# A change to a kernel

A Trainium2 kernel in Tile. Each change is traced through the code before it is run; then its result is given, and at the end why.

## The inputs

From the reference program:

~~~python
kernel_name = 'mk_seq_postln_d1_jaxref_r4_b56138'
_drawn_inputs = setup_inputs
def setup_inputs(seed: int=0):
    np.random.seed(seed)
    _w = jnp.asarray
    def _L0_attn_setup():
        import jax, jax.numpy as jnp
        import numpy as np
        import math
        D_MODEL = 512
        NUM_HEADS = 16
        HEAD_DIM = D_MODEL // NUM_HEADS
        key = jax.random.key(seed)
        k_x, k_wqkv, k_bqkv, k_wo, k_bo = jax.random.split(key, 5)
        B, S = (2, 512)
        scale = 1.0 / math.sqrt(D_MODEL)
        return {'x': jax.random.normal(k_x, (B, S, D_MODEL), dtype=jnp.float32), 'w_qkv': jax.random.normal(k_wqkv, (3 * D_MODEL, D_MODEL), dtype=jnp.float32) * scale, 'b_qkv': jax.random.normal(k_bqkv, (3 * D_MODEL,), dtype=jnp.float32) * 0.01, 'w_out': jax.random.normal(k_wo, (D_MODEL, D_MODEL), dtype=jnp.float32) * scale, 'b_out': jax.random.normal(k_bo, (D_MODEL,), dtype=jnp.float32) * 0.01}
    _L0_attn_in = _L0_attn_setup()
    def _L0_ffn_setup():
        import jax, jax.numpy as jnp
        import numpy as np
        ZERO_POINT = 128.0
        def _dequant(wq, scale):
            return (wq.astype(jnp.float32) - ZERO_POINT) * scale[:, None]
        key = jax.random.key(seed)
        ks = jax.random.split(key, 7)
        H, I = (512, 2048)
        B, S = (2, 512)
        hidden_state = jax.random.normal(ks[0], (B, S, H), dtype=jnp.float32)
        gate_w = jax.random.randint(ks[1], (I, H), 0, 64, dtype=jnp.int32)
        up_w = jax.random.randint(ks[2], (I, H), 0, 64, dtype=jnp.int32)
        down_w = jax.random.randint(ks[3], (H, I), 0, 64, dtype=jnp.int32)
        gate_scale = jax.random.uniform(ks[4], (I,), dtype=jnp.float32) * 0.02
        up_scale = jax.random.uniform(ks[5], (I,), dtype=jnp.float32) * 0.02
        down_scale = jax.random.uniform(ks[6], (H,), dtype=jnp.float32) * 0.02
        return {'hidden_state': hidden_state, 'gate_w': gate_w, 'gate_scale': gate_scale, 'up_w': up_w, 'up_scale': up_scale, 'down_w': down_w, 'down_scale': down_scale}
    _L0_ffn_in = _L0_ffn_setup()
    _d = {'L0_attn_x': _L0_attn_in['x'], 'L0_attn_w_qkv': _L0_attn_in['w_qkv'], 'L0_attn_b_qkv': _L0_attn_in['b_qkv'], 'L0_attn_w_out': _L0_attn_in['w_out'], 'L0_attn_b_out': _L0_attn_in['b_out'], 'L0_ffn_gate_w': _L0_ffn_in['gate_w'], 'L0_ffn_gate_scale': _L0_ffn_in['gate_scale'], 'L0_ffn_up_w': _L0_ffn_in['up_w'], 'L0_ffn_up_scale': _L0_ffn_in['up_scale'], 'L0_ffn_down_w': _L0_ffn_in['down_w'], 'L0_ffn_down_scale': _L0_ffn_in['down_scale']}
    _x0 = _d['L0_attn_x']
    _d['L0_attn_x'] = jax.random.normal(jax.random.fold_in(jax.random.key(seed), 1), (4, 512, 512), dtype=_x0.dtype)
    del _x0
    return _d
def setup_inputs(seed=0):
    import zlib
    import numpy as np
    out = dict(_drawn_inputs(seed))
    spreads = {}
    factors = {}
    for name, (base, spread) in spreads.items():
        noise = np.random.default_rng([zlib.crc32(name.encode()), seed]).standard_normal(out[name].shape)
        drawn = base * np.exp(spread * noise) if base else spread * noise
        out[name] = jnp.asarray(drawn.astype(out[name].dtype))
    for name, factor in factors.items():
        out[name] = (out[name] * factor).astype(out[name].dtype)
    return out
~~~

## The kernel

This version passes the check below.

~~~python
import math
from contextlib import ExitStack
import concourse.bass as bass
import concourse.tile as tile
from concourse import mybir
from concourse.bass import ts
from concourse.masks import make_identity
from concourse._compat import with_exitstack
F32 = mybir.dt.float32
F32R = mybir.dt.float32r
I32 = mybir.dt.int32
AF = mybir.ActivationFunctionType
ALU = mybir.AluOpType
AX = mybir.AxisListType
PSUM = bass.MemoryType.PSUM
EPS = 1e-5
ZERO_POINT = 128.0
MASKED = -3.0e38
HI, LO = 0, 1
NBA, NBF = 5, 3
NKT = 3
TLS = True
NQ = 2
NU = 62
GROUP = 4
PREFETCH = 6
BACKLOG = 12.0
CENG = "d"
SLOT = "Q T0 | S0 S1 a3 V | e T1 | S2 | T2 A0 | T3 S3 M | A1 A2"
PHI = ("dve", "dve", "dve", "dve")
PLO = ("pool", "dve", "pool", "dve")
@with_exitstack
def tile_attention_ffn_postln(
    ctx: ExitStack,
    tc: tile.TileContext,
    x: bass.AP,
    xT: bass.AP,
    w_qkT: bass.AP,
    w_vT: bass.AP,
    b_qk: bass.AP,
    b_v: bass.AP,
    w_outT: bass.AP,
    b_out: bass.AP,
    gate_wT: bass.AP,
    gate_s: bass.AP,
    up_wT: bass.AP,
    up_s: bass.AP,
    down_wT: bass.AP,
    down_s: bass.AP,
    out: bass.AP,
):
    nc = tc.nc
    P = 128
    B, D, S = xT.shape
    FF = gate_wT.shape[1]
    HD = 32
    NDC = D // P
    NFC = FF // P
    NT = S // P
    NP = D // (2 * HD)
    NPAIR = B * NP
    QSCALE = 1.0 / math.sqrt(HD)
    HALF = P // 2
    DR = bass.MemoryType.DRAM
    const = ctx.enter_context(tc.tile_pool(name="const", bufs=1))
    small = ctx.enter_context(tc.tile_pool(name="small", bufs=4))
    work = ctx.enter_context(tc.tile_pool(name="work", bufs=2))
    ps = ctx.enter_context(tc.tile_pool(name="ps", bufs=1, space=PSUM))
    dram = ctx.enter_context(tc.tile_pool(name="dram", bufs=1, space=DR))
    def bank(name, fill=False):
        return ps.tile([P, S], F32, tag="f" if fill else "a", name=name, bufs=NBF if fill else NBA)
    def u(name, dt=F32R):
        return work.tile([P, S], dt, tag="u", name=name, bufs=NU)
    ident = const.tile([P, P], F32, name="ident")
    make_identity(nc, ident)
    ident_r = const.tile([P, P], F32R, name="ident_r")
    nc.vector.tensor_copy(ident_r, ident)
    mask = const.tile([P, S], F32, name="mask")
    nc.gpsimd.memset(mask, 0.0)
    nc.gpsimd.affine_select(
        out=mask[:, S - P :], in_=mask[:, S - P :], compare_op=ALU.is_ge, fill=MASKED, base=0,
        pattern=[[-1, P]], channel_multiplier=1,
    )
    eps = const.tile([P, 1], F32, name="eps")
    nc.gpsimd.memset(eps, EPS)
    neghalf = const.tile([P, 1], F32, name="neghalf")
    nc.gpsimd.memset(neghalf, -0.5)
    q_dram = dram.tile([B, NDC, 3 * P, S], F32, name="q_dram")
    k_dram = dram.tile([B, NDC, 3 * P, S], F32, name="k_dram")
    v_dram = dram.tile([B, NT * 2, P, D], F32, name="v_dram")
    w_dram = dram.tile([3 * NFC, P, S], F32, name="w_dram")
    x1_dram = dram.tile([B * S, D], F32, name="x1_dram")
    bqk_sb = const.tile([P, 2 * NDC], F32, name="bqk_sb")
    bv_sb = const.tile([P, D], F32, name="bv_sb")
    bo_sb = const.tile([P, D], F32, name="bo_sb")
    ds_sb = const.tile([P, D], F32, name="ds_sb")
    gs_sb = const.tile([P, NFC], F32, name="gs_sb")
    us_sb = const.tile([P, NFC], F32, name="us_sb")
    gh_sb = const.tile([P, NFC], F32, name="gh_sb")
    gu_sb = const.tile([P, NFC], F32, name="gu_sb")
    def to_hi(eng, hi, src):
        if eng == "pool":
            nc.gpsimd.tensor_scalar(hi, src, 1.0, 1.0, ALU.mult, ALU.mult)
        elif eng == "dve":
            nc.vector.tensor_copy(hi, src)
        else:
            nc.scalar.copy(hi, src)
    def to_lo(eng, lo, src, hi):
        e = nc.gpsimd if eng == "pool" else nc.vector
        e.tensor_tensor(lo, src, hi.bitcast(F32), ALU.subtract)
    def split(name, src, hi_eng, lo_eng):
        hi, lo = u(f"{name}_hi"), u(f"{name}_lo")
        to_hi(hi_eng, hi, src)
        to_lo(lo_eng, lo, src, hi)
        return hi, lo
    PAIRS = ((HI, HI), (HI, LO), (LO, HI))
    ws, xs, done, st_done, av_done = {}, {}, set(), set(), set()
    def load_w(t, c, src, engs):
        s = u(f"ws_{t}_{c}", F32)
        nc.sync.dma_start(s, src)
        ws[t, c] = split(f"w_{t}_{c}", s, *engs)
    def load_x(b, c, engs):
        s = u(f"xs_{b}_{c}", F32)
        nc.sync.dma_start(s, xT[b, ts(c, P), :])
        xs[b, c] = split(f"x_{b}_{c}", s, *engs)
    def qk_unit(b, t, hg):
        a = bank(f"qk_{b}_{t}_{hg}", True)
        n = 0
        for c in range(NDC):
            for hw, hx in PAIRS:
                nc.tensor.matmul(
                    a, ws[t, c][hw][:, ts(hg, P)], xs[b, c][hx],
                    start=(n == 0), stop=(n == 3 * NDC - 1),
                )
                n += 1
        hi, lo = u(f"qkh_{b}_{t}_{hg}"), u(f"qkl_{b}_{t}_{hg}")
        bias = bqk_sb[:, t * NDC + hg : t * NDC + hg + 1]
        nc.scalar.activation(hi, a, AF.Identity, bias=bias)
        nc.vector.scalar_tensor_tensor(lo, a, bias, hi.bitcast(F32), ALU.add, ALU.subtract)
        done.add(("qk", b, t, hg))
        dst = (q_dram, k_dram)[t][b, hg].rearrange("(i p) s -> p i s", p=P)
        twice = hi.bitcast(F32).unsqueeze(1).to_broadcast([P, 2, S])
        if t == 0:
            nc.sync.dma_start(dst[:, 0::2, :], twice)
            nc.sync.dma_start(dst[:, 1, :], lo.bitcast(F32))
        else:
            nc.sync.dma_start(dst[:, 0:2, :], twice)
            nc.sync.dma_start(dst[:, 2, :], lo.bitcast(F32))
    def v_unit(b, tt):
        a = bank(f"v_{b}_{tt}", True)
        n = 0
        for c in range(NDC):
            for hx, hw in PAIRS:
                nc.tensor.matmul(
                    a, xs[b, c][hx][:, ts(tt, P)], ws[2, c][hw],
                    start=(n == 0), stop=(n == 3 * NDC - 1),
                )
                n += 1
        v = u(f"v_{b}_{tt}", F32)
        nc.vector.tensor_tensor(v, a, bv_sb, ALU.add)
        for l, part in enumerate(split(f"v_{b}_{tt}", v, "act", "pool")):
            nc.sync.dma_start(v_dram[b, 2 * tt + l], part.bitcast(F32))
        done.add(("v", b, tt))
    k_tiles, v_tiles = [], []
    for i in range(NKT):
        k_tiles.append(const.tile([P, 2, S], F32R, name=f"kstack{i}"))
    for i in range(2):
        vt = const.tile([P, 2, 2 * NT, HALF], F32R, name=f"vpair{i}")
        nc.gpsimd.memset(vt.bitcast(F32), 0.0)
        v_tiles.append(vt)
    sel = work.tile([P, 2, S], F32, tag="p", name="sel")
    nc.gpsimd.memset(sel[96:100], 0.0)
    for r in (0, 2):
        nc.gpsimd.affine_select(
            out=sel[96:100], in_=sel[96:100], compare_op=ALU.not_equal, fill=1.0, base=-r,
            pattern=[[-1, 2], [0, S]], channel_multiplier=1,
        )
    for kt in k_tiles:
        nc.gpsimd.tensor_scalar(kt[96:100], sel[96:100], 1.0, 1.0, ALU.mult, ALU.mult)
    spread_f = const.tile([8, 4, HD], F32, name="spread_f")
    nc.gpsimd.memset(spread_f, 0.0)
    for r in (0, 4):
        nc.gpsimd.affine_select(
            out=spread_f, in_=spread_f, compare_op=ALU.not_equal, fill=1.0, base=-r,
            pattern=[[-1, 4], [0, HD]], channel_multiplier=1,
        )
    spread = const.tile([8, 4, HD], F32R, name="spread")
    nc.gpsimd.tensor_scalar(spread, spread_f, 1.0, 1.0, ALU.mult, ALU.mult)
    qst, kst, vst = {}, {}, {}
    def load_qk(t):
        b, hp = divmod(t, NP)
        need({("qk", b, i, hp // 2) for i in (0, 1)})
        assert t < NKT or (t - NKT, NT - 1) in st_done
        hg, r0 = hp // 2, (hp % 2) * 2
        q = work.tile([P, 2, S], F32R, tag="qstack", name=f"qst_{t}", bufs=NQ)
        k = k_tiles[t % NKT]
        for dst, src in ((q, q_dram), (k, k_dram)):
            nc.sync.dma_start(
                dst[0:96].bitcast(F32),
                src[b, hg].rearrange("(r h) s -> r h s", h=4)[:, r0 : r0 + 2, :],
            )
        qst[t], kst[t] = q, k
    def load_v(t):
        b, hp = divmod(t, NP)
        need({("v", b, tt) for tt in range(NT)})
        assert t < 2 or (t - 2, NT - 1) in av_done
        v = v_tiles[t % 2]
        for j in range(2):
            h = 2 * hp + j
            nc.sync.dma_start(
                v[:, j].bitcast(F32)[:, :, j * HD : (j + 1) * HD],
                v_dram[b, :, :, h * HD : (h + 1) * HD].rearrange("c p d -> p c d"),
            )
        vst[t] = v
    mx, tot, rt = {}, {}, {}
    def s_unit(t, qt):
        n = (qt + 1) * P
        st_done.add((t, "S", sum((t, "S", i) in st_done for i in range(1, NT + 1)) + 1))
        if qt == 0:
            mx[t] = small.tile([P, NT, 2], F32, tag="mx", name=f"mx_{t}")
            tot[t] = small.tile([P, NT, 2], F32, tag="tot", name=f"tot_{t}")
        if qt < 2:
            a = bank(f"sc_{t}_{qt}")
            sc = [a[:, j * n : (j + 1) * n] for j in range(2)]
        else:
            sc = [bank(f"sc_{t}_{qt}_{j}")[:, :n] for j in range(2)]
        for j in range(2):
            nc.tensor.matmul(
                sc[j], qst[t][0:96, j, ts(qt, P)], kst[t][0:96, j, :n], start=True, stop=True
            )
        for j in range(2):
            nc.vector.tensor_tensor_reduce(
                sc[j], sc[j], mask[:, S - n :], 1.0, MASKED, ALU.add, ALU.max,
                mx[t][:, qt, j : j + 1],
            )
        nms = small.tile([P, 2], F32, tag="nms", name=f"nms_{t}_{qt}")
        nc.vector.tensor_scalar(nms, mx[t][:, qt, :], -QSCALE, None, ALU.mult)
        for j in range(2):
            nc.scalar.activation(
                sc[j], sc[j], AF.Exp, bias=nms[:, j : j + 1], scale=QSCALE,
                accum_out=tot[t][:, qt, j : j + 1],
            )
    def rows(name, hl, k):
        a = bank(name)
        for qt in range(NT):
            nc.tensor.transpose(a[0:k, ts(qt, P)].bitcast(F32R), hl[:, qt], ident_r)
        return a
    def max_unit(t):
        assert (t, "S", NT) in st_done
        st_done.add((t, "M"))
        hl = small.tile([P, NT, 2, 2], F32R, tag="mhl", name=f"mhl_{t}")
        nc.vector.tensor_scalar(hl[:, :, HI, :], mx[t], -1.0, None, ALU.mult)
        nc.vector.scalar_tensor_tensor(
            hl[:, :, LO, :], mx[t], -1.0, hl[:, :, HI, :].bitcast(F32), ALU.mult, ALU.subtract
        )
        a = rows(f"mrow_{t}", hl.rearrange("p t l j -> p t (l j)"), 4)
        for j in range(2):
            nc.scalar.copy(qst[t][96:100, j, :], a[0:4, :])
    pT, avs = {}, {}
    def st_unit(t, kc):
        n = S - kc * P
        assert (t, "M") in st_done
        if kc >= 2:
            a = bank(f"st_{t}_{kc}")
            st = [a[:, j * n : (j + 1) * n] for j in range(2)]
        else:
            st = [bank(f"st_{t}_{kc}_{j}")[:, :n] for j in range(2)]
        p = work.tile([P, 2, S], F32, tag="p", name=f"p_{t}_{kc}")[:, :, :n]
        for j in range(2):
            nc.tensor.matmul(
                st[j], kst[t][0:100, j, ts(kc, P)], qst[t][0:100, j, kc * P :],
                start=True, stop=True,
            )
        if kc >= 2:
            nc.scalar.activation(
                p, a[:, : 2 * n].rearrange("p (j n) -> p j n", j=2), AF.Exp, scale=QSCALE
            )
        else:
            for j in range(2):
                nc.scalar.activation(p[:, j, :], st[j], AF.Exp, scale=QSCALE)
        nc.gpsimd.affine_select(
            out=p[:, :, :P], in_=p[:, :, :P], compare_op=ALU.is_ge, fill=0.0, base=0,
            pattern=[[0, 2], [1, P]], channel_multiplier=-1,
        )
        hl = work.tile([P, 2, 2, n], F32R, tag=f"pT{kc}", name=f"pT_{t}_{kc}", bufs=1)
        to_hi(PHI[kc], hl[:, HI], p)
        to_lo(PLO[kc], hl[:, LO], p, hl[:, HI])
        pT[t, kc] = hl
        st_done.add((t, kc))
    def av_unit(t, kc):
        if kc == 0:
            avs[t] = bank(f"av_{t}")
        hl = pT.pop((t, kc))
        av_done.add((t, kc))
        assert kc < NT - 1 or all((t, i) in av_done for i in range(NT))
        for j in range(2):
            for l in (HI, LO):
                nc.tensor.matmul(
                    avs[t][:, kc * P :], vst[t][:, j, 2 * kc : 2 * kc + 2, :].rearrange("p l d -> p (l d)"), hl[:, l, j, :],
                    start=(kc == j == l == 0), stop=(kc == NT - 1 and j == l == 1),
                )
    oT, oT_f = {}, {}
    def end_unit(t):
        b, hp = divmod(t, NP)
        hg, odd = hp // 2, hp % 2
        assert (t, NT - 1) in av_done
        a = avs.pop(t)
        low = u(f"vlow_{t}", F32)
        nc.scalar.copy(low[0:HALF], a[HALF:P, :])
        if not odd:
            oT_f[b, hg] = u(f"oTf_{b}_{hg}", F32)
            rt[b, hg] = small.tile([P, NT, 4], F32, tag="rt", name=f"rt_{b}_{hg}")
        o = oT_f[b, hg]
        nc.vector.tensor_tensor(
            o[odd * HALF : (odd + 1) * HALF], a[0:HALF, :], low[0:HALF], ALU.add
        )
        r = rt[b, hg]
        nc.vector.reciprocal(r[:, :, 2 * odd : 2 * odd + 2], tot[t])
        if odd:
            hl = small.tile([P, NT, 2, 4], F32R, tag="rhl", name=f"rhl_{b}_{hg}")
            nc.vector.tensor_copy(hl[:, :, HI, :], r)
            nc.vector.tensor_tensor(
                hl[:, :, LO, :], r, hl[:, :, HI, :].bitcast(F32), ALU.subtract
            )
            a = rows(f"rrow_{t}", hl.rearrange("p t l j -> p t (l j)"), 8)
            r8 = u(f"r8_{t}")
            nc.scalar.copy(r8[0:8], a[0:8, :])
            nc.tensor.matmul(
                a, spread.rearrange("r h d -> r (h d)"), r8[0:8], start=True, stop=True
            )
            nc.vector.tensor_tensor(o, a, o, ALU.mult)
            oT[b, hg] = split(f"oT_{b}_{hg}", o, "pool", "pool")
    def layernorm(tag, dst, src):
        st = small.tile([P, 6], F32, tag="st", name=f"st_{tag}")
        nc.vector.bn_stats(st, src)
        mv = small.tile([P, 2], F32, tag="mv", name=f"mv_{tag}")
        nc.vector.bn_aggr(mv, st)
        var = small.tile([P, 1], F32, tag="var", name=f"var_{tag}")
        nc.gpsimd.tensor_tensor(var, mv[:, 1:2], eps, ALU.add)
        rstd = small.tile([P, 1], F32, tag="rstd", name=f"rstd_{tag}")
        nc.gpsimd.tensor_tensor(rstd, var, neghalf, ALU.pow)
        nc.vector.tensor_scalar(dst, src, mv[:, 0:1], rstd, ALU.subtract, ALU.mult)
    X1 = {}
    def out_unit(b, tt):
        t = u(f"xres_{b}_{tt}", F32)
        nc.sync.dma_start(t, x[ts(b * NT + tt, P), :])
        nc.gpsimd.tensor_tensor(t, t, bo_sb, ALU.add)
        a = bank(f"op_{b}_{tt}", True)
        n = 0
        for c in range(NDC):
            for ho, hw in PAIRS:
                nc.tensor.matmul(
                    a, oT[b, c][ho][:, ts(tt, P)], ws[3, c][hw],
                    start=(n == 0), stop=(n == 3 * NDC - 1),
                )
                n += 1
        nc.vector.tensor_tensor(t, a, t, ALU.add)
        layernorm(f"a{b}_{tt}", t, t)
        nc.sync.dma_start(x1_dram[ts(b * NT + tt, P), :], t)
        X1[b, tt] = t
    def w_source(i):
        kind, fc = divmod(i, NFC)
        if kind == 2:
            return down_wT[ts(fc, P), :]
        return (gate_wT, up_wT)[kind][:, ts(fc, P)].rearrange("(c p) n -> p c n", p=P)
    def load_wf(b, i):
        w = u(f"w_{b}_{i}")
        if b > 0:
            nc.sync.dma_start(w.bitcast(F32), w_dram[i])
            return w
        s = u(f"wi_{i}", I32)
        nc.sync.dma_start(s if i >= 2 * NFC else s.rearrange("p (c n) -> p c n", n=P), w_source(i))
        if CENG[i % len(CENG)] == "d":
            nc.vector.tensor_scalar(w, s, -ZERO_POINT, None, ALU.add)
        else:
            nc.gpsimd.tensor_scalar(w, s, -ZERO_POINT, 1.0, ALU.add, ALU.mult)
        nc.sync.dma_start(w_dram[i], w.bitcast(F32))
        return w
    NG = NFC // GROUP
    w_order = []
    for g in range(NG):
        for fc in range(g * GROUP, (g + 1) * GROUP):
            w_order += [fc, NFC + fc]
        w_order += [2 * NFC + fc for fc in range(g * GROUP, (g + 1) * GROUP)]
    w_stream = [(b, i) for b in range(B) for i in w_order]
    wf = {}
    w_pos = [0]
    def prefetch(b, i):
        upto = b * len(w_order) + w_order.index(i) + PREFETCH
        while w_pos[0] < min(upto + 1, len(w_stream)):
            bb, ii = w_stream[w_pos[0]]
            wf[bb, ii] = load_wf(bb, ii)
            w_pos[0] += 1
    x1T = {}
    def x1T_unit(b, c):
        a = bank(f"tx_{b}_{c}", True)
        for tt in range(NT):
            nc.tensor.transpose(a[:, ts(tt, P)], X1[b, tt][:, ts(c, P)], ident)
        hi, lo = u(f"x1h_{b}_{c}"), u(f"x1l_{b}_{c}")
        nc.scalar.copy(hi, a)
        to_lo("dve", lo, a, hi)
        x1T[b, c] = hi, lo
    gate_ps, hs = {}, {}
    def gate_unit(b, fc, up):
        i = fc + (NFC if up else 0)
        prefetch(b, i)
        a = bank(f"gu_{b}_{i}", True)
        w = wf.pop((b, i))
        n = 0
        for c in range(NDC):
            for l in (HI, LO):
                nc.tensor.matmul(
                    a, w[:, ts(c, P)], x1T[b, c][l], start=(n == 0), stop=(n == 2 * NDC - 1)
                )
                n += 1
        if not up:
            th = u(f"th_{b}_{fc}", F32)
            nc.scalar.activation(th, a, AF.Tanh, scale=gh_sb[:, fc : fc + 1])
            nc.vector.scalar_tensor_tensor(th, th, 1.0, a, ALU.add, ALU.mult)
            gate_ps[b, fc] = th
        else:
            h = u(f"h_{b}_{fc}", F32)
            nc.vector.scalar_tensor_tensor(
                h, a, gu_sb[:, fc : fc + 1], gate_ps.pop((b, fc)), ALU.mult, ALU.mult
            )
            hs[b, fc] = split(f"h_{b}_{fc}", h, "act", "pool")
    ys = {}
    def down_unit(b, g, tt):
        fcs = range(g * GROUP, (g + 1) * GROUP)
        for fc in fcs:
            prefetch(b, 2 * NFC + fc)
        a = bank(f"dn_{b}_{g}_{tt}", True)
        n = 0
        for fc in fcs:
            for l in (HI, LO):
                nc.tensor.matmul(
                    a, hs[b, fc][l][:, ts(tt, P)], wf[b, 2 * NFC + fc],
                    start=(n == 0), stop=(n == 2 * GROUP - 1),
                )
                n += 1
        if g == 0:
            y = u(f"y_{b}_{tt}", F32)
            nc.scalar.copy(y, a)
            ys[b, tt] = y
            return
        y = ys[b, tt]
        nc.vector.tensor_tensor(y, a, y, ALU.add)
        if g == NG - 1:
            nc.gpsimd.tensor_tensor(y, y, ds_sb, ALU.mult)
            nc.gpsimd.tensor_tensor(y, y, X1[b, tt], ALU.add)
            layernorm(f"f{b}_{tt}", y, y)
            nc.sync.dma_start(out[ts(b * NT + tt, P), :], y)
    def ffn_units(b):
        units = [(0.5, lambda c=c: x1T_unit(b, c)) for c in range(NDC)]
        for g in range(NG):
            for fc in range(g * GROUP, (g + 1) * GROUP):
                units += [(1.73, lambda fc=fc, up=up: gate_unit(b, fc, up)) for up in (0, 1)]
            units += [(0.43 * GROUP, lambda g=g, tt=tt: down_unit(b, g, tt)) for tt in range(NT)]
        return units
    for c in range(NDC):
        load_w(0, c, w_qkT[ts(c, P), 0:D], ("act", "dve"))
        load_x(0, c, ("dve", "pool"))
    nc.sync.dma_start(bqk_sb, b_qk)
    for c in range(NDC):
        load_w(1, c, w_qkT[ts(c, P), D : 2 * D], ("act", "dve"))
    for c in range(NDC):
        load_w(2, c, w_vT[ts(c, P), :], ("act", "dve"))
    nc.sync.dma_start(bv_sb, b_v.partition_broadcast(P))
    def late_loads():
        nc.sync.dma_start(bo_sb, b_out.partition_broadcast(P))
        nc.sync.dma_start(ds_sb, down_s.partition_broadcast(P))
        nc.sync.dma_start(gs_sb, gate_s)
        nc.sync.dma_start(us_sb, up_s)
        nc.vector.tensor_scalar(gh_sb, gs_sb, 0.5, None, ALU.mult)
        nc.vector.tensor_tensor(gu_sb, gh_sb, us_sb, ALU.mult)
        for c in range(NDC):
            load_w(3, c, w_outT[ts(c, P), :], ("act", "pool"))
    def qk_units(b, hgs):
        return [(2.6, lambda t=t, hg=hg: qk_unit(b, t, hg)) for hg in hgs for t in range(2)]
    def v_units(b):
        return [(2.6, lambda tt=tt: v_unit(b, tt)) for tt in range(NT)]
    fill = []
    credit = [0.0]
    def filler(us):
        credit[0] += us
        while fill and credit[0] > 0:
            w, f = fill.pop(0)
            f()
            credit[0] -= w
    def need(units):
        while units - done:
            fill.pop(0)[1]()
    for _, f in qk_units(0, [0]) + v_units(0):
        f()
    fill += qk_units(0, [1, 2, 3])
    for b in range(1, B):
        fill.append((0, lambda b=b: [load_x(b, c, ("act", "pool")) for c in range(NDC)]))
        fill += qk_units(b, [0]) + v_units(b) + qk_units(b, [1, 2, 3])
    late_loads()
    load_qk(0)
    load_v(0)
    load_qk(1)
    for qt in range(NT):
        s_unit(0, qt)
    max_unit(0)
    NSUB = len(SLOT.split("|"))
    def end(t):
        end_unit(t)
        b, hp = divmod(t, NP)
        if hp == NP - 1:
            fill[0:0] = [(2.6, lambda tt=tt: out_unit(b, tt)) for tt in range(NT)]
            fill.extend(ffn_units(b))
    for t in range(NPAIR):
        b, hp = divmod(t, NP)
        nxt = t + 1 < NPAIR
        for i, ops in enumerate(SLOT.split("|")):
            for op in ops.split():
                k = op[0]
                n = int(op[1]) if len(op) > 1 else 0
                if k == "S" and nxt:
                    s_unit(t + 1, n)
                elif k == "M" and nxt:
                    max_unit(t + 1)
                elif k == "T":
                    st_unit(t, n)
                elif k == "A":
                    av_unit(t, n)
                elif k == "E":
                    end(t)
                elif k == "a" and t > 0:
                    av_unit(t - 1, n)
                elif k == "e" and t > 0:
                    end(t - 1)
                elif k == "Q" and t + 2 < NPAIR:
                    load_qk(t + 2)
                elif k == "V" and nxt:
                    load_v(t + 1)
            left = 0 if b == 0 else BACKLOG
            steps = (NP - hp) * NSUB - i
            filler((max(0, sum(w for w, _ in fill) - left) - credit[0]) / steps)
    for op in SLOT.replace("|", " ").split():
        if op[0] == "a":
            av_unit(NPAIR - 1, int(op[1]))
        elif op[0] == "e":
            end(NPAIR - 1)
    for _, f in fill:
        f()
def kernel(**inputs):
    import numpy as np
    import concourse.bacc as bacc
    from concourse.bass_utils import run_bass_kernel_spmd
    a = {k: np.asarray(v) for k, v in inputs.items()}
    x = a["L0_attn_x"]
    B, S, D = x.shape
    FF = a["L0_ffn_gate_w"].shape[0]
    w_qkv, b_qkv = a["L0_attn_w_qkv"], a["L0_attn_b_qkv"]
    def by_dim(v):
        v = v[: 2 * D].reshape(2 * D // 128, 4, 32, -1)
        return v.transpose(0, 2, 1, 3).reshape(2 * D, -1)
    laid = {
        "x": x.reshape(B * S, D),
        "xT": x.transpose(0, 2, 1),
        "w_qkT": by_dim(w_qkv).T,
        "w_vT": w_qkv[2 * D :].T,
        "b_qk": by_dim(b_qkv).reshape(2 * D // 128, 128).T,
        "b_v": b_qkv[2 * D :].reshape(1, D),
        "w_outT": a["L0_attn_w_out"].T,
        "b_out": a["L0_attn_b_out"].reshape(1, D),
        "gate_wT": a["L0_ffn_gate_w"].T,
        "gate_s": a["L0_ffn_gate_scale"].reshape(FF // 128, 128).T,
        "up_wT": a["L0_ffn_up_w"].T,
        "up_s": a["L0_ffn_up_scale"].reshape(FF // 128, 128).T,
        "down_wT": a["L0_ffn_down_w"].T,
        "down_s": a["L0_ffn_down_scale"].reshape(1, D),
    }
    nc = bacc.Bacc("TRN2", target_bir_lowering=False, num_devices=1)
    arrays, args = {}, []
    for name, v in laid.items():
        v = np.ascontiguousarray(v)
        arrays[f"in_{name}_dram"] = v
        args.append(
            nc.dram_tensor(
                f"in_{name}_dram", v.shape, mybir.dt.from_np(v.dtype), kind="ExternalInput"
            ).ap()
        )
    args.append(nc.dram_tensor("out_0_dram", (B * S, D), F32, kind="ExternalOutput").ap())
    with tile.TileContext(nc, schedule_with_timeline_sim=TLS) as tc:
        tile_attention_ffn_postln(tc, *args)
    r = run_bass_kernel_spmd(nc, [arrays], core_ids=[0])
    return r.results[0]["out_0_dram"].reshape(B, S, D)
~~~

## The check

Each version is built for the chip and then run in the instruction-level simulator with its race detector on. The run must end, and the outputs must be finite and agree with the reference within bounds. A version can fail by a data race, a semaphore race, a deadlock, NaN or inf, wrong values, a read of memory that it has not written, or a refusal by the build. The simulator fills memory that was never written with NaN and refuses most reads of bytes that still belong to an earlier tile. Tile gives a tile its slot at its first write; tiles of one tag take their slots in the order in which the code first writes them, while other ready work may be reordered; a deadlock over slots is found when the kernel is built.

## Change 1, to the kernel above

~~~diff
--- before.py
+++ after.py
@@ -21,11 +21,12 @@
 NKT = 3
 TLS = True
 NQ = 2
-NU = 62
+NU = 44
 GROUP = 4
 PREFETCH = 6
 BACKLOG = 12.0
 CENG = "d"
+TAGS = {"th": 4, "low": 2, "oTf": 2, "wi": 3, "w": 14}
 SLOT = "Q T0 | S0 S1 a3 V | e T1 | S2 | T2 A0 | T3 S3 M | A1 A2"
 PHI = ("dve", "dve", "dve", "dve")
 PLO = ("pool", "dve", "pool", "dve")
@@ -69,8 +70,9 @@
     dram = ctx.enter_context(tc.tile_pool(name="dram", bufs=1, space=DR))
     def bank(name, fill=False):
         return ps.tile([P, S], F32, tag="f" if fill else "a", name=name, bufs=NBF if fill else NBA)
-    def u(name, dt=F32R):
-        return work.tile([P, S], dt, tag="u", name=name, bufs=NU)
+    def u(name, dt=F32R, tag="u"):
+        n = NU if tag == "u" else TAGS[tag]
+        return work.tile([P, S], dt, tag=tag, name=name, bufs=n)
     ident = const.tile([P, P], F32, name="ident")
     make_identity(nc, ident)
     ident_r = const.tile([P, P], F32R, name="ident_r")
@@ -305,10 +307,10 @@
         hg, odd = hp // 2, hp % 2
         assert (t, NT - 1) in av_done
         a = avs.pop(t)
-        low = u(f"vlow_{t}", F32)
+        low = u(f"vlow_{t}", F32, "low")
         nc.scalar.copy(low[0:HALF], a[HALF:P, :])
         if not odd:
-            oT_f[b, hg] = u(f"oTf_{b}_{hg}", F32)
+            oT_f[b, hg] = u(f"oTf_{b}_{hg}", F32, "oTf")
             rt[b, hg] = small.tile([P, NT, 4], F32, tag="rt", name=f"rt_{b}_{hg}")
         o = oT_f[b, hg]
         nc.vector.tensor_tensor(
@@ -323,7 +325,7 @@
                 hl[:, :, LO, :], r, hl[:, :, HI, :].bitcast(F32), ALU.subtract
             )
             a = rows(f"rrow_{t}", hl.rearrange("p t l j -> p t (l j)"), 8)
-            r8 = u(f"r8_{t}")
+            r8 = u(f"r8_{t}", F32R, "low")
             nc.scalar.copy(r8[0:8], a[0:8, :])
             nc.tensor.matmul(
                 a, spread.rearrange("r h d -> r (h d)"), r8[0:8], start=True, stop=True
@@ -364,11 +366,11 @@
             return down_wT[ts(fc, P), :]
         return (gate_wT, up_wT)[kind][:, ts(fc, P)].rearrange("(c p) n -> p c n", p=P)
     def load_wf(b, i):
-        w = u(f"w_{b}_{i}")
+        w = u(f"w_{b}_{i}", F32R, "w")
         if b > 0:
             nc.sync.dma_start(w.bitcast(F32), w_dram[i])
             return w
-        s = u(f"wi_{i}", I32)
+        s = u(f"wi_{i}", I32, "wi")
         nc.sync.dma_start(s if i >= 2 * NFC else s.rearrange("p (c n) -> p c n", n=P), w_source(i))
         if CENG[i % len(CENG)] == "d":
             nc.vector.tensor_scalar(w, s, -ZERO_POINT, None, ALU.add)
@@ -414,12 +416,12 @@
                 )
                 n += 1
         if not up:
-            th = u(f"th_{b}_{fc}", F32)
+            th = u(f"th_{b}_{fc}", F32, "th")
             nc.scalar.activation(th, a, AF.Tanh, scale=gh_sb[:, fc : fc + 1])
             nc.vector.scalar_tensor_tensor(th, th, 1.0, a, ALU.add, ALU.mult)
             gate_ps[b, fc] = th
         else:
-            h = u(f"h_{b}_{fc}", F32)
+            h = u(f"h_{b}_{fc}", F32, "th")
             nc.vector.scalar_tensor_tensor(
                 h, a, gu_sb[:, fc : fc + 1], gate_ps.pop((b, fc)), ALU.mult, ALU.mult
             )
~~~

### Trace

1. The hunks in order.
   - `NU = 62` becomes `NU = 44`: tag "u" in pool `work` has 44 slots of [128, 512] 4-byte elements, 2048 B per partition each.
   - `TAGS` adds five tags: th 4, low 2, oTf 2, wi 3, w 14, which is 25 slots.
   - `u(name, dt, tag)` selects the tag and its count.
   - `vlow` and `r8` move to "low"; `oTf` moves to "oTf".
   - `w` moves to "w", `wi` to "wi"; `th` and `h` move to "th".
   - No shape, engine, PSUM bank or DRAM index changes.

2. Space. Slots go from 62 to 44 + 25 = 69, so 141312 B. The rest of `work`: "p" 2 × 4096 = 8192, "qstack" 2 × 4096 = 8192, pT0 to pT3 8192 + 6144 + 4096 + 2048 = 20480. `work` sums to 178176 B.
   - `const`: two identities 1024, mask, bv, bo and ds 8192, eps, neghalf and bqk 96 (padded to 32 each), gs, us, gh and gu 256, kstack 3 × 4096 = 12288, vpair 2 × 4096 = 8192, spread_f and spread 1024. That is 31072 B.
   - `small`: 480 B over its ten tags, times 4 buffers, 1920 B.
   - Total 211168 B. The Trainium skill's SBUF page gives about 208 KiB usable. It fits with about 1,700 B to spare, which is thin but does not close as a refusal.

3. Tag "w". Can 14 slots starve? `prefetch` loads up to `w_order.index(i) + PREFETCH`. At a gate at position p, positions p to p+6 are live: 7. The first `down_unit` of a group prefetches through the last of its 4 down tiles plus 6: 10 live. The stream crosses batches in the same order, and later `down_unit` calls of the group add none. 10 ≤ 14, closed. Tag "wi": each `wi` dies after the convert that follows it; 3 suffice.

4. Tag "th". In `gate_unit`, `th` is held in `gate_ps` until the next up unit, where `h` is made; `h` dies after `split`. Two are live at once, under 4. Tag "low": `vlow` dies at the add into `o`, before `r8` is written; `r8` dies at the spread matmul. Tag "oTf": one tile per `hg`, live from the even `end_unit` to the `split` in the odd one. 2 suffice. All closed.

5. Tag "u", start-up. What remains in "u": staging tiles, `ws` hi/lo, `xs` hi/lo, `qkh`/`qkl`, `v` and its hi/lo, `oT` hi/lo, `xres`, `x1h`/`x1l`, `h` hi/lo, `y`. NDC = 512/128 = 4. `load_w` for t = 0, 1, 2 makes 3 × 4 × 2 = 24 lasting tiles; `load_x(0, c)` makes 8. That is 32. `v_unit(0, ·)` adds `v`, hi and lo: 35. `late_loads` adds `ws[3, c]`, 8 more: 40, with one dead staging tile at a time on the way (peak 38 + 3 = 41). No trouble up to here.

6. How long do the 40 live? `ws[0, c]` and `ws[1, c]` are read by `qk_unit(b, t, hg)` up to b = 3, `ws[2, c]` by `v_unit(3, 3)`, and `ws[3, c]` by `out_unit(3, ·)`. B = 4, and `fill` holds the projections of all batches in order: six qk units of b = 0, then for b = 1, 2, 3 a `load_x` followed by 2 qk, 4 v and 6 qk units. `xs[b]` is all needed until `qk_units(b, [3])`, and `xs[b+1]` is loaded only after that. So inside the projections in `fill`, except the tail of b = 3, 32 + 8 = 40 "u" tiles are held.

7. What else is held meanwhile? `end_unit` at an odd pair makes `oT[b, hg] = split(...)`, 2 tiles in "u", read only by `out_unit`. The outputs of b = 0 are put in `fill` by `end(7)`, which runs at t = 8 through the `e` op. `end(1)` runs at t = 2 and `end(3)` at t = 4. So from t = 2 on, 42 tiles are held; from t = 4 on, 44.

8. Are projections still left then? `left = 0` for b = 0 and `steps = (NP - hp) * NSUB - i` spread the 42 units over NP × NSUB = 8 × 8 = 64 steps, about 0.66 per step, emptying `fill` only at the end of t = 7. `need` pulls only a few forward: t = 0 needs hg 1 of b = 0, t = 2 hg 2, t = 4 hg 3. At t = 2, sub-slot 2 (step 18), about 12 units are done. The v units of b = 2 are numbers 20 to 23, near steps 30 to 36, so after `end(1)`.

9. Run `v_unit(2, tt)` after `end(1)`. Held: `ws` 32, `xs[2]` 8, `oT[0, 0]` 2, total 42 of 44. `v = u(...)` takes slot 43; `split` takes hi as 44; lo would be the 45th. `to_lo` computes `lo = src - hi`, so it reads `v` and hi, and neither `v` nor hi can be released before it. No slot is free for lo.

10. Could reordering free one? Tiles of one tag are first written in code order, so no later "u" tile can be written before this lo.
    - `oT[0, 0]` is released by `out_unit(0, ·)`, which also reads `oT[0, 3]`, a later "u" tile.
    - `ws[0..2]` are released only by b = 3 units, which need `xs[3]`, a later "u" tile; `ws[3]` later still.
    - `xs[2]` is released after the remaining v units and six qk units. Their matmuls may run ahead, but only into the 3 banks of tag "f", and a bank is released only once its result is read out into a later "u" tile.

    Nothing can proceed far enough: a cycle.

11. Does the finding hang on the exact step count? If this unit came before `end(1)`, the state after `end(3)` decides: 40 + 4 = 44 held with about half the projections outstanding, so the next `qk_unit` finds no slot for its hi tile. At `end(5)` in t = 6 the held count would reach 46, with b = 3 units still pending. Any distribution that leaves projections until t = 7 meets a shortage. With 62 slots the same count, plus `vlow`, `oTf` and `r8`, stayed around 50.

12. Later phases, briefly. During FFN of b = 0, "u" would hold `ws[3]` 8, X1 4, x1T 8, h hi/lo 8, y 4, that is 32 plus the `oT` of the batch in attention; this is the phase 44 appears to suit. The attention of b = 0 with every weight resident is the phase that it does not.

13. Weighing. The added tags are adequate, the bytes fit by about 1,700, and no unwritten or stale bytes are read, since the changed lines only pick another tag. The one fault is certain on every schedule: in batch 0's attention "u" must hold 45 or more tiles at once with 44 slots, and the tiles that would be freed wait on tiles later in the same tag. The forecast is a slot deadlock, found when the kernel is built.

Verdict before the run: it deadlocks (chance of passing: 4 in 100).

### Result

The version deadlocked.

~~~text
DeadlockException: Deadlock detected!
Tile wi_22_3016 (needed by I-3017, InstDMACopy from kernel.py::374) is waiting for a slot of tag 'wi' of pool 'work' (bufs=3); all of that tag's slots are held by wi_21_3006, wi_5_3001, wi_6_3011.
Tile w_0_5_3000 (needed by I-3003, InstTensorScalarPtr from kernel.py::376) is waiting for a slot of tag 'w' of pool 'work' (bufs=14); all of that tag's slots are held by w_0_0_2647, w_0_16_2652, w_0_17_2662, w_0_18_2672, w_0_19_2708, w_0_1_2657, w_0_20_2937, w_0_2_2667, w_0_32_2757, w_0_33_2782, w_0_34_2816, w_0_35_2859, w_0_3_2677, w_0_4_2910.
Tile v_2_0_lo_1325 (needed by I-1327, InstTensorTensor from kernel.py::112) is waiting for a slot of tag 'u' of pool 'work' (bufs=44); all of that tag's slots are held by oT_0_0_hi_1014, oT_0_0_lo_1015, v_2_0_1322, v_2_0_hi_1324, w_0_0_hi_128, w_0_0_lo_129, w_0_1_hi_140, w_0_1_lo_141, w_0_2_hi_152, w_0_2_lo_153, w_0_3_hi_164, w_0_3_lo_165, w_1_0_hi_177, w_1_0_lo_178, w_1_1_hi_183, w_1_1_lo_184, w_1_2_hi_189, w_1_2_lo_190, w_1_3_hi_195, w_1_3_lo_196, w_2_0_hi_201, w_2_0_lo_202, w_2_1_hi_207, w_2_1_lo_208, w_2_2_hi_213, w_2_2_lo_214, w_2_3_hi_219, w_2_3_lo_220, w_3_0_hi_354, w_3_0_lo_355, w_3_1_ [cut]
Tile qk_2_0_1_1501 (needed by I-1502, InstMatmult from kernel.py::133) is waiting for a slot of tag 'f' of pool 'ps' (bufs=3); all of that tag's slots are held by v_2_1_1359, v_2_2_1388, v_2_3_1449.
Tile oTf_0_3_2171 (needed by I-2173, InstTensorTensor from kernel.py::316) is waiting for a slot of tag 'oTf' of pool 'work' (bufs=2); all of that tag's slots are held by oTf_0_1_1251, oTf_0_2_1699.
Tile r8_7_2356 (needed by I-2357, InstTensorCopy from kernel.py::329) is waiting for a slot of tag 'low' of pool 'work' (bufs=2); all of that tag's slots are held by vlow_6_2169, vlow_7_2344.
Tile qst_11_2517 (needed by I-2518, InstDMACopy from kernel.py::200) is waiting for a slot of tag 'qstack' of pool 'work' (bufs=2); all of that tag's slots are held by qst_10_2304, qst_9_2091.
[cut]
~~~

## Trying a fix

Step 9 found this fault: tile v_2_0_lo_1325 waits on tag 'u' (bufs=44), whose printed holders include v_2_0, v_2_0_hi and oT_0_0 hi/lo; the list is cut. By the count of step 11, 46 lasting tiles plus three in v_unit require at least 49 slots.

~~~diff
--- before.py
+++ after.py
@@ -22,10 +22,10 @@
 TLS = True
 NQ = 2
-NU = 44
+NU = 50
 GROUP = 4
 PREFETCH = 6
 BACKLOG = 12.0
 CENG = "d"
-TAGS = {"th": 4, "low": 2, "oTf": 2, "wi": 3, "w": 14}
+TAGS = {"th": 2, "low": 2, "oTf": 2, "wi": 2, "w": 10}
 SLOT = "Q T0 | S0 S1 a3 V | e T1 | S2 | T2 A0 | T3 S3 M | A1 A2"
 PHI = ("dve", "dve", "dve", "dve")
~~~

The peak in "u" is 32 weights, 8 inputs, 6 oT halves and 3 tiles of v_unit: 49 under 50. The later FFN phase needs at most 44. Tag "w" has exactly its peak of 10, "th" exactly 2, and "wi" needs 1, so code order stays feasible. The slots sum to 68 and the total to 209120 B, below about 208 KiB. A miscount at the exact tags is the main risk, and it is small. Chance of passing: 90 in 100.

The patched version passed the check.

The run confirms that the patched version builds and gives right values in the check; it was not run on a chip. The patch cures the fault and keeps all five tags, giving up run-ahead slots in "w", "th" and "wi". The two changed lines were not tested apart, so 49 as the least count is by the code alone. Loading `ws[3]` only before `out_unit` is another place to mend, by count alone; it was not run.

## Why change 1 failed

The deciding rule is that tiles of one tag are first written in code order: a tag deadlocks when its next tile has no slot and every holder's last reader waits on that tile or a later one. The rule comes from the check's terms, the counts from the code. Before the change `NU = 62` protected these lines, with slots to spare while the projections ran.

On a chip. The build stops while the instructions are being ordered, so no program exists and nothing reaches a chip.

The trace in hindsight. Steps 9 and 10 decided it: the trace named the lo tile of `v_unit(2, tt)` and the reason that no holder could leave.

Step 8 has false counts. "NP × NSUB = 8 × 8 = 64 steps": `SLOT` splits into 7 parts, so there are 8 × 7 = 56 steps. At t = 0 `need` takes two of the 42 units before the first call of `filler`, so "about 0.66 per step" should be 40/56, about 0.71. "(step 18)": `end(1)` stands at 2 × 7 + 2 = step 16, and 14 units are done there, not "about 12". "near steps 30 to 36" is too late, about 25 to 30. The order after `end(1)` survives.

The message bears out that order, since the oT pair of that call is among the holders. In step 11, "Any distribution that leaves projections until t = 7 meets a shortage" is too wide. If only qk units of batch 3 were left when `end(1)` ran, `ws[2]` would already be released, and 24 weights, 8 inputs, 6 `oT` halves and a unit's hi and lo make 40, under 44. Step 11's alternatives were not run; the patched version uses its count of 46 and adds the three tiles of a `v_unit` of batch 3.

To carry over. When a shared slot tag is given fewer slots or split into private tags, count the tiles left in the shared tag at each phase, including phases where the private tags stand empty. Wherever the tag is full, check that at least one holder's readers can all finish without the next tile in code order or a later tile of that tag, directly or through another tag such as the banks.
